# A change to a kernel

A Trainium2 kernel in raw Bass. Each change is traced through the code before it is run; then its result is given, and at the end why.

## The inputs

From the reference program:

~~~python
kernel_name = 'mk_adaln_d1_jaxref_r4_bd0e4c'
~~~

The reference program's inputs, by name, type and shape:

~~~text
L0_attn_hidden_states: float32 [4, 1024, 256]
L0_attn_Wq: float32 [256, 256]
L0_attn_Wk: float32 [256, 256]
L0_attn_Wv: float32 [256, 256]
L0_attn_Wg: float32 [256, 256]
L0_attn_Wo: float32 [256, 256]
L0_attn_lepe_w: float32 [256, 1, 5]
L0_attn_lepe_b: float32 [256]
L0_ffn_router_weight: float32 [32, 256]
L0_ffn_e_score_bias: float32 [32]
L0_ffn_gate_up_proj: float32 [32, 256, 256]
L0_ffn_down_proj: float32 [32, 256, 128]
L0_ffn_shared_gate_w: float32 [256, 256]
L0_ffn_shared_up_w: float32 [256, 256]
L0_ffn_shared_down_w: float32 [256, 256]
L0_c: float32 [4, 256]
L0_wmod: float32 [256, 1536]
~~~

## The kernel

This version passes the check below. Parts that the changes do not touch are left out, as marked.

~~~python
from contextlib import ExitStack
import numpy as np
import concourse.bass as bass
from concourse import mybir
F32 = mybir.dt.float32
I32 = mybir.dt.int32
U32 = mybir.dt.uint32
ALU = mybir.AluOpType
ACT = mybir.ActivationFunctionType
AX_X = mybir.AxisListType.X
PE, DVE, ACTE = mybir.EngineType.PE, mybir.EngineType.DVE, mybir.EngineType.Activation
P = 128
B, S, D = 4, 1024, 256
H, DK = 8, 32
HW = DK // 2
C = D // P
HC = H // C
VW = P + 2
TILES = S // P
HALF = 512
HALVES = S // HALF
TPH = HALF // P
PAIRS = TILES // 2
# ... lines 24 to 26 left out
PAD = TAPS // 2
E, I, TOPK = 32, 128, 6
# ... lines 29 to 37 left out
REGION = T + P
# ... lines 39 to 48 left out
PART = TPH
PARTS = NT // PART
ORDER = [0, 1, PARTS - 2, PARTS - 1] + list(range(2, PARTS - 2))
BEFORE = 4
LAST = list(range(BEFORE, PARTS))
TAIL = [i for pair in zip(LAST, range(BEFORE)) for i in pair]
FULL = (T - S) * TOPK // P - E
assert FULL == BLOCKS // 2 and FULL % UNROLL == 0
def adaln_block_kernel(nc, x, w_q, w_k, w_v, w_g, w_o, lepe_w, lepe_b, w_router, e_bias, w_experts,
                       w_sg, w_su, w_sd, c_t, w_mod, rope_dim, consts, rank_consts, out):
    ctx = ExitStack()
    with ctx:
# ... lines 61 to 69 left out
        ps_narrow = psum("ps_narrow", [P, 2, 512])
        ps_wide = psum("ps_wide", [P, 2, 2, 512])
        ps_kv = psum("ps_kv", [P, C, 512])
# ... lines 73 to 75 left out
        ident = cst[:, 0:P]
# ... lines 77 to 81 left out
        before = rcst[:, 0:P]
# ... lines 83 to 96 left out
        arena = sb("arena", [P, ARENA])
# ... lines 98 to 121 left out
        vt = take(C, S + 2 * PAD)
        k_sb = take(TILES, D)
# ... lines 124 to 134 left out
        num = take(HALVES, C, HALF)
        qt = take(C, S)
# ... lines 137 to 141 left out
        vsum = take(C)
        kvm = take(C, P)
        ksm = take(C, HC)
        rden = take(P)
# ... lines 146 to 155 left out
        h2 = take(TILES, D)
        rden_x = take(TILES, P, overlay=h2_at + TILES * D // 2, rows_=TILES * H)
# ... lines 158 to 210 left out
        spare_v, spare_a = sb("spare_v", [P, 1]), sb("spare_a", [P, 4])
# ... lines 212 to 232 left out
        s_kvt, s_kvc = sem("s_v_turned"), sem("s_v_copied")
        s_ropet, s_rope = sem("s_rope_turned"), sem("s_rope_copied")
        s_qkp, s_vp, s_gp = sem("s_qk_projected"), sem("s_vt_projected"), sem("s_g_projected")
        s_qk, s_qkread, s_vt, s_g = sem("s_qk_rotated"), sem("s_qk_read"), sem("s_vt_copied"), sem("s_g_copied")
        s_vsum = sem("s_v_summed")
        s_kv = sem("s_kv_summed")
        s_kvm = sem("s_kv_masked")
        s_den, s_rden = sem("s_den_summed"), sem("s_rden")
        s_rdt, s_rdx = sem("s_rden_turned"), sem("s_rden_spread")
        s_num, s_numc = sem("s_num_summed"), sem("s_num_copied")
        s_rdb = sem("s_rden_broadcast")
# ... lines 244 to 252 left out
        s_tap, s_hrow = sem("s_first_tap"), sem("s_rows_copied")
# ... lines 254 to 292 left out
        def _(sp):
            sp.dma_start(x2[:, 0:TILES, :], x_v[0]).then_inc(s_x_first, 16)
            for dst, src in MOD_LOADS:
                sp.dma_start(dst, src).then_inc(s_w_mod, 16)
            for dst, src in PROJ_LOADS:
                sp.dma_start(dst, src).then_inc(s_w_proj, 16)
            for dst, src in LOADS:
                sp.dma_start(dst, src).then_inc(s_w, 16)
# ... lines 301 to 304 left out
            def keep_h2(b):
                sp.wait_ge(s_h2t, (b + 1) * PAIRS)
                for hf in range(HALVES):
                    sp.dma_start(h2_cols[b * HALVES + hf], h2t[:, :, hf * HALF:(hf + 1) * HALF]).then_inc(s_stored, 16)
            for dst, src in SHARED_LOADS:
                sp.dma_start(dst, src).then_inc(s_shared_in, 16)
# ... lines 311 to 314 left out
            sp.wait_ge(s_stored, 16 + 16 * (B - 1) * HALVES)
            sp.wait_ge(s_gp, B * HALVES)
            load_h2(0)
            load_h2(1)
            sp.wait_ge(s_kv, B)
# ... lines 320 to 322 left out
            sp.wait_ge(s_x2, B * HALVES)
# ... lines 324 to 328 left out
            def write_padding(e):
                first = sp.value_load(pad_at[0:1, e:e + 1], min_val=0, max_val=E * REGION - P)
                sp.dma_start(rows[bass.ds(first, P), :], pad_row[:]).then_inc(s_pad, 16)
# ... lines 332 to 364 left out
            for n in range(PARTS):
                if n >= FIN:
                    sp.wait_ge(s_res, n - FIN + 1)
                first = ORDER[TAIL[n]] * PART * P
                for k in BY_PE + BY_DVE:
                    sp.dma_start(fin[n % FIN][k], outs[k * T + first:k * T + first + PART * P, :].rearrange(
                        "(t p) d -> p t d", p=P)).then_inc(s_fin_pe[n] if k in BY_PE else s_fin[n], 16)
        @block.gpsimd
        def _(pool):
# ... lines 374 to 380 left out
            for b in range(B):
                pool.wait_ge(s_slot, b + 2)
                pool.wait_ge(s_hrow, 1 + (b + 1) * PAIRS)
# ... lines 384 to 391 left out
                                             oob_is_err=False).then_inc(s_put[u], 16)
                n = AHEAD + j // EVERY
                if j % EVERY == EVERY - 1 and n < TILES * TOPK:
                    scatter_row(B - 1, n)
        @block.scalar
        def _(act):
# ... lines 398 to 403 stand in the diff
                at_norm = slice(SECOND_AT * TILES, (SECOND_AT + 1) * TILES) if norm else slice(
                    FIRST_AT[b] * TILES, (FIRST_AT[b] + 1) * TILES)
                neg_mean, squares = neg_means[:, at_norm], sq[:, at_norm]
                for t in range(TILES):
                    if norm == 1 and t % TPH == 0:
                        act.wait_ge(s_x2, b * HALVES + t // TPH + 1)
                        alone(t // TPH)
                    elif t == 0:
                        alone(0)
                    last = nc.scalar.activation(dump[:, t:t + 1, :], x2[:, b * TILES + t:b * TILES + t + 1, :], ACT.Identity,
                                                scale=-1.0 / D, accum_out=neg_mean[:, t:t + 1])
                last.then_inc(s_means[norm], 1)
                act.wait_ge(s_means[norm], b + 1)
                alone(2)
                for t in range(TILES):
                    last = nc.scalar.activation(dump[:, t:t + 1, :], x2[:, b * TILES + t:b * TILES + t + 1, :], ACT.Square,
                                                bias=neg_mean[:, t:t + 1], accum_out=squares[:, t:t + 1])
                last.then_inc(s_squares[norm], 1)
            def shared_silu(i):
                act.wait_ge(s_sg, i + 1)
                nc.scalar.activation(mid[i], ps_wide[:, 0], ACT.Silu).then_inc(s_sgs, 1)
# ... lines 425 to 428 left out
            def second_norm(b):
                act.wait_ge(s_rs, b + 3)
                scaled(h2, b, SECOND_AT, s_xhat2)
            def scaled(to, b, at_norm, done):
                for t in range(TILES):
                    col = slice(at_norm * TILES + t, at_norm * TILES + t + 1)
                    last = nc.scalar.activation(to[:, t:t + 1, :], x2[:, b * TILES + t:b * TILES + t + 1, :], ACT.Identity,
                                                bias=shifts[:, col], scale=rs_y[:, col])
                    if t % 2:
                        last.then_inc(done, 1)
            act.wait_ge(s_x_first, 16)
            norm_sums(0, 0, lepe_rows)
            first_norm(0)
            def body(b, front, back, follows):
                def copy_h1(b, p):
# ... lines 444 to 456 stand in the diff
                        last = nc.scalar.activation(vt[:, c, PAD + hf * HALF:PAD + (hf + 1) * HALF], ps_wide[:, slot, c],
                                                    ACT.Identity, accum_out=vsum_h[:, c, hf:hf + 1])
                    last.then_inc(s_vt, 1)
                def copy_g(hf, slot):
                    act.wait_ge(s_gp, b * HALVES + hf + 1)
                    nc.scalar.copy(gt[:, :, hf * HALF:(hf + 1) * HALF], ps_wide[:, slot]).then_inc(s_g, 1)
                if isinstance(b, int) and b == 0:
                    act.wait_ge(s_ropet, 1)
                    for i in range(2):
                        last = nc.scalar.copy(rope_rows[:, i], ps_wide[:, i].rearrange("p a (t n) -> p (a t) n", n=P)[:, :, 0:HW])
                    last.then_inc(s_rope, 1)
                    act.wait_ge(s_bcol, 1)
                    for p in range(PAIRS):
                        copy_h1(0, p)
                a = b - 1
                def first_tap():
                    act.wait_ge(s_vt, b * HALVES + HALVES)
                    for c in range(C):
                        last = nc.scalar.activation(lepe[:, c], vt[:, c, 0:S], ACT.Identity, bias=lb[:, c:c + 1],
                                                    scale=lw[:, c, 0:1])
                    last.then_inc(s_tap, 1)
                def copy_h2(p):
                    if p == 0:
                        act.wait_ge(s_stored, 16 + a * (16 * HALVES))
                        act.wait_ge(s_bcol, 2)
# ... lines 482 to 488 stand in the diff
                    act.wait_ge(s_lgm, b)
                    nc.scalar.activation(prob, logit, ACT.Exp).then_inc(s_exp, 1)
                def copy_rows(p):
                    if p == 0 and a >= 2:
                        act.wait_ge(s_scat[a - 2], 16 * TILES * TOPK)
# ... lines 494 to 499 stand in the diff
                if not front:
                    shared_silu(0)
                    shared_silu(1)
                if front:
# ... lines 504 to 514 stand in the diff
                    first_tap()
                    act.wait_ge(s_squares[0], 2)
                    norm_sums(0, 2, hrow_even[:, :, 0:D])
                if back:
                    for p in range(PAIRS):
# ... lines 520 to 550 stand in the diff
            def copy_block(j, u, early):
                act.wait_ge(s_xbt, j + 1)
                if not early:
                    act.wait_ge(s_gu, j - 1)
                nc.scalar.copy(xbt[:, u % 2, :], ps_narrow[:, u % 2, 0:C * P]).then_inc(s_xbc, 1)
            def silu(j, u, early):
# ... lines 557 to 559 left out
                nc.scalar.activation(hsil[:, u % 2, :], ps_wide[:, 0, u % 2, 0:P], ACT.Silu).then_inc(s_hs, 1)
# ... lines 561 to 565 left out
            def steps(g, first, last):
                for u in range(UNROLL):
                    j = g * UNROLL + u
                    if not (last and u == UNROLL - 1):
                        copy_block(j + 1, u + 1, first and u == 0)
                    if not (last and u >= UNROLL - 3):
                        copy_weights(j + 3, u + 3, first and u == 0)
                    silu(j, u, first and u < 2)
# ... lines 574 to 602 left out
        def _(pe):
            mm = nc.tensor.matmul
# ... lines 605 to 627 left out
            def second_columns():
                for m in range(2 * C):
                    for c in range(C):
                        first = 3 * D + m * P
# ... lines 632 to 640 left out
            def shared_gate(i):
# ... lines 642 to 645 left out
                else:
                    pe.wait_ge(s_shared_in, 16 * len(SHARED_LOADS))
                    pe.wait_ge(s_x2, B * HALVES - 1)
                shared(wsg, i, 0, s_sg)
            def shared_up(i):
                if i:
                    pe.wait_ge(s_sm, i)
                else:
                    pe.wait_ge(s_x2, B * HALVES)
                shared(wsu, i, 1, s_su)
            def shared_down(i):
# ... lines 657 to 659 left out
                for t in range(PART):
                    for c in range(C):
                        last = mm(ps_kv[:, t // 2, (t % 2) * D:(t % 2 + 1) * D], mid[i][:, c, t * P:(t + 1) * P],
                                  wsd[:, c, :], start=(c == 0), stop=(c == C - 1))
                last.then_inc(s_sd, 1)
            def shared_down_onto(i, into):
                pe.wait_ge(s_sm, i + 1)
                for t in range(PART):
                    for c in range(C):
                        last = mm(into[:, t // 2, (t % 2) * D:(t % 2 + 1) * D], mid[i][:, c, t * P:(t + 1) * P],
                                  wsd[:, c, :], start=False, stop=(t % 2 == 1 and c == C - 1))
                return last
            def count(late_half, ps):
                pe.wait_ge(s_slot, B + late_half)
                last = mm(ps[0:E, 1, 0:1], seen[:, 0, :], ones[:, 0:1], start=True, stop=True)
                if late_half:
                    last = mm(ps[0:1, 1, E:2 * E], ones[:, 0:1], seen[:, 0, :], start=True, stop=True)
                last.then_inc(s_cnt, 1)
            def starts(late_half, ps):
                pe.wait_ge(s_nb, late_half + 1)
                mm(ps[0:E, 1, 1:2], before[0:E, 0:E], ecol[:, 4 * late_half:4 * late_half + 1], start=True,
                   stop=True).then_inc(s_end, 1)
            def find(late_half, ps):
                pe.wait_ge(s_cmp, late_half + 1)
                mm(ps[0:1, 1, P:P + FULL], ones[0:E, 0:1], ended, start=True, stop=True)
                if late_half:
                    mm(ps[0:1, 1, 2 * P:2 * P + FULL], ecol[:, 3:4], ended, start=True, stop=False)
                    last = mm(ps[0:1, 1, 2 * P:2 * P + FULL], ecol[:, 6:7], started, start=False, stop=True)
                else:
                    last = mm(ps[0:1, 1, 2 * P:2 * P + FULL], ecol[:, 0:1], ended, start=True, stop=True)
                last.then_inc(s_find, 1)
            def body(b, front, back, follows):
                a = b - 1
                def turn(src, ready, done, first, p):
# ... lines 694 to 700 stand in the diff
                    for i in range(TPH):
# ... lines 702 to 708 stand in the diff
                        pe.wait_ge(s_h2t, a * PAIRS + p - 1)
                    elif front:
                        pe.wait_ge(s_h1, b * PAIRS + 3 + p)
                    turn(h2, s_xhat2, s_tr2, a * PAIRS, p)
                def turn_rows(p):
                    if p == 1:
                        pe.wait_ge(s_lgm, b)
                    elif p >= 2:
                        pe.wait_ge(s_hrow, 1 + a * PAIRS + p - 1)
                    for i in range(2):
                        tok = slice((2 * p + i) * P, (2 * p + i + 1) * P)
                        for c in range(C):
                            last = nc.tensor.transpose(ps_narrow[:, (p + 1) % 2, i * D + c * P:i * D + (c + 1) * P],
                                                       h2t[:, c, tok], ident)
                    last.then_inc(s_rowt, 1)
                def project_rows(w, lhs, hf, slot, done):
                    for i in range(TPH):
                        for c in range(C):
                            first = (hf * TPH + i) * P
                            last = mm(ps_wide[:, slot, i // 2, (i % 2) * D:(i % 2 + 1) * D], lhs[:, c, first:first + P],
                                      w[:, c, :], start=(c == 0), stop=(c == C - 1))
                    last.then_inc(done, 1)
                def project(w, rhs, hf, slot, done):
                    for m in range(C):
                        for c in range(C):
                            last = mm(ps_wide[:, slot, m], w[:, c, m * P:(m + 1) * P], rhs[:, c, hf * HALF:(hf + 1) * HALF],
                                      start=(c == 0), stop=(c == C - 1))
                    last.then_inc(done, 1)
                def among_logits(w, rhs, hf, slot, done):
                    for i in range(PAIRS):
                        m, c = i // C, i % C
                        wide = mm(ps_wide[:, slot, m], w[:, c, m * P:(m + 1) * P], rhs[:, c, hf * HALF:(hf + 1) * HALF],
                                  start=(c == 0), stop=(c == C - 1))
                        pe.wait_ge(s_h2t, a * PAIRS + PAIRS)
                        for t in (2 * i, 2 * i + 1):
                            for d in range(C):
                                last = mm(ps_narrow[:, 0, t * E:(t + 1) * E], h2t[:, d, t * P:(t + 1) * P], wr[:, d, :],
# ... lines 746 to 748 left out
                def project_out(hf):
                    for i in range(TPH):
                        t = hf * TPH + i
                        for c in range(C):
                            last = mm(ps_wide[:, hf, i // 2, (i % 2) * D:(i % 2 + 1) * D], num[:, hf, c, i * P:(i + 1) * P],
                                      wo_g[:, c, :], start=(c == 0), stop=(c == C - 1))
                    last.then_inc(s_wo, 1)
                def rank():
                    pe.wait_ge(s_mask, b)
                    pe.wait_ge(s_hrow, 1 + a * PAIRS + 3)
                    mm(ps_narrow[:, 1, 0:TILES * E], before, mask, start=True, stop=False)
                    mm(ps_narrow[:, 1, 0:TILES * E], ones, seen[:, 0:TILES, :], start=False, stop=True).then_inc(s_rank, 1)
                def numerator(hf, m):
                    mm(ps_kv[:, m] if hf else ps_wide[:, 1, m], kvm[:, m, :], qt[:, m, hf * HALF:(hf + 1) * HALF],
                       start=True, stop=True).then_inc(s_num, 1)
                def broadcast(hf):
                    for m in range(C):
                        last = mm(ps_wide[:, hf, m], head_rows[:, m * P:(m + 1) * P],
# ... lines 767 to 773 stand in the diff
                    if p >= 2:
                        pe.wait_ge(s_h1, (b + 1) * PAIRS + p - 1)
                    turn(xhat, s_xhat, s_tr, (b + 1) * PAIRS, p)
                first = b == 0
                hurry, tabled = front and back, front and back and not follows
                if front:
                    if first:
                        pe.wait_ge(s_bcol, 1)
                        for p in range(PAIRS):
# ... lines 783 to 785 left out
                    pe.wait_ge(s_h1, b * PAIRS + 2)
                    if first:
                        pe.wait_ge(s_rope, 1)
                    else:
                        pe.wait_ge(s_x2, b * HALVES - 1)
                    project(wq, h1t, 0, 0, s_qkp)
                    if not first:
                        pe.wait_ge(s_x2, b * HALVES)
                    project_rows(wk, h1t, 0, 1, s_qkp)
                    if first:
                        mod_rows(0)
                    pe.wait_ge(s_qkread, b * 4 + 1)
                    project(wv, h1t, 0, 0, s_vp)
                    pe.wait_ge(s_h1, b * PAIRS + 4)
                    pe.wait_ge(s_qkread, b * 4 + 2)
                    project(wv, h1t, 1, 1, s_vp)
# ... lines 802 to 810 stand in the diff
                    pe.wait_ge(s_g, b * HALVES + 1)
                    project_rows(wk, h1t, 1, 0, s_qkp)
                    if first:
                        mod_rows(2)
                    if back:
                        turn_h2(2)
                        turn_h2(3)
                    pe.wait_ge(s_qkread, b * 4 + 3)
                    if back:
# ... lines 820 to 824 left out
                if not front:
                    shared_gate(0)
                    shared_up(0)
                    shared_gate(1)
                    shared_down(0)
                    pe.wait_ge(s_rdx, b)
                    pe.wait_ge(s_taken, b)
                    pe.wait_ge(s_table, 1)
                    for p in range(PAIRS):
# ... lines 834 to 852 stand in the diff
                    shared_up(2)
                if front:
                    if first:
                        pe.wait_ge(s_mod_row, B)
                    pe.wait_ge(s_kvc, (b + 1) * HALVES)
                    pe.wait_ge(s_qk, b * 4 + 4)
                    for c in range(C):
                        for t in range(TILES):
                            last = mm(ps_kv[:, c, 0:P + 1], k_sb[:, t, c * P:(c + 1) * P], v_sb[:, t, c, 0:P + 1],
# ... lines 862 to 884 stand in the diff
                    broadcast(0)
                    pe.wait_ge(s_numc, b * HALVES + 1)
                    broadcast(1)
                    if follows:
                        turn_next(1)
                    if tabled:
                        count(0, ps_narrow)
                        starts(0, ps_narrow)
                    pe.wait_ge(s_wg, b + 1)
                    pe.wait_ge(s_o, b * HALVES + 1)
                    project_out(0)
                    if tabled:
                        find(0, ps_narrow)
                    if follows:
                        turn_next(2)
                        turn_next(3)
                    pe.wait_ge(s_o, b * HALVES + 2)
# ... lines 902 to 910 left out
            def turn_block(j, n, u, early):
# ... lines 912 to 914 left out
                for c in range(C):
                    last = nc.tensor.transpose(ps_narrow[:, u % 2, c * P:(c + 1) * P], xb[:, u, c * P:(c + 1) * P], ident)
                last.then_inc(s_xbt, 1)
            def gate_up(j, u, early):
# ... lines 919 to 922 left out
                for half in range(2):
                    for c in range(C):
                        first = c * 2 * I + half * I
                        last = mm(ps_wide[:, 0, u % 2, half * P:(half + 1) * P], wgu[:, u % 4, first:first + I],
                                  xbt[:, u % 2, c * P:(c + 1) * P], start=(c == 0), stop=(c == C - 1))
                last.then_inc(s_gu, 1)
            def down(j, e, u, early):
# ... lines 930 to 932 left out
                mm(ps_wide[:, 1, u % 2, 0:D], hmid[:, u % 2, :], wall[:, bass.ds(e, 1), DOWN:DOWN + D],
                   start=True, stop=True).then_inc(s_y, 1)
            def steps(g, first, last):
                for u in range(UNROLL):
                    j = g * UNROLL + u
                    if not (last and u == UNROLL - 1):
                        turn_block(j + 1, g * LAPS + (u + 1) // BUF, (u + 1) % BUF, first and u == 0)
# ... lines 940 to 980 left out
        def _(dve):
            v = nc.vector
            linked = [0]
            def link(ins):
                ins.then_inc(s_link, 1)
                linked[0] += 1
                dve.wait_ge(s_link, linked[0])
# ... lines 988 to 999 left out
            v.memset(spare_a[:], 0.0).then_inc(s_spare, 1)
# ... lines 1001 to 1005 left out
            v.memset(rden, 0.0).then_inc(s_taken, 1)
            v.memset(vt[:, :, 0:PAD], 0.0)
            v.memset(vt[:, :, PAD + S:PAD + S + PAD], 0.0)
            v.memset(v_sb[:, :, :, P:VW], 1.0).then_inc(s_hrow, 1)
# ... lines 1010 to 1012 left out
            v.tensor_copy(sc_b, sc.rearrange("p c b -> p (c b)")[:, :, None].to_broadcast([P, C * B, P])).then_inc(s_cond_spread, 1)
            dve.wait_ge(s_mod_sums, 1)
            v.tensor_copy(mod_col[:, 0:C, :], ps_narrow[:, 0, 0:C * B].rearrange("p (m b) -> p m b", b=B))
            v.tensor_scalar(mod_col[:, C:2 * C, :], ps_narrow[:, 0, C * B:2 * C * B].rearrange("p (m b) -> p m b", b=B),
                            1.0, None, ALU.add).then_inc(s_bcol, 1)
            dve.wait_ge(s_w, WAIT_W)
            v.tensor_scalar(pad_row[:, D + E:ROW], pad_no.to_broadcast([P, E]), float(OUT_ROWS - T), None,
                            ALU.add).then_inc(s_pad_row, 1)
            v.tensor_scalar(tok, tok0, -float(T), None, ALU.add)
            dve.wait_ge(s_w_proj, WAIT_PROJ)
            def mod_rows(b):
                dve.wait_ge(s_mod_sums, b + 2)
                for i in range(2):
                    src = ps_kv[:, i, 0:D]
# ... lines 1027 to 1036 left out
            def second_columns():
# ... lines 1038 to 1040 left out
                v.tensor_scalar(mod_col[:, 3 * C:4 * C, :], sums[:, C:2 * C], 1.0, None, ALU.add).then_inc(s_bcol, 1)
            def gate_of(n):
                return mod_row[:, n * PART // TILES, 1:2, :].to_broadcast([P, PART, D])
            def shared_mid(i):
                dve.wait_ge(s_sgs, i + 1)
                dve.wait_ge(s_su, i + 1)
                v.tensor_tensor(mid[i], mid[i], ps_wide[:, 1], ALU.mult).then_inc(s_sm, 1)
            def shared_add(i):
# ... lines 1049 to 1052 left out
                v.tensor_tensor(part, part, by_tile, ALU.add).then_inc(s_sx, 1)
            def body(b, front, back, follows):
                a = b - 1
                def rotate_rows(hf, slot, n):
                    tiles = slice(hf * TPH, (hf + 1) * TPH)
                    k_rows = ps_wide[:, slot].rearrange("p a (t g n) -> p (a t) g n", t=2, n=HW)
                    for to, i in ((straight, 0), (turned, 1)):
                        last = v.tensor_tensor(to.rearrange("p a (t g n) -> p (a t) g n", t=2, n=HW), k_rows,
                                               rope_rows[:, i, tiles, None, :].to_broadcast([P, TPH, 2 * H, HW]), ALU.mult)
                    last.then_inc(s_qkread, 1)
                    dve.wait_ge(s_qkread, b * 4 + n)
                    in_rows = [to.rearrange("p a (t h c n) -> p (a t) h c n", t=2, h=2, c=C) for to in (straight, turned)]
                    out_rows = k_sb[:, tiles, :].rearrange("p t (c h n) -> p t h c n", c=C, h=2)
                    v.tensor_tensor(out_rows[:, :, 0], in_rows[0][:, :, 0], in_rows[1][:, :, 1], ALU.subtract)
                    v.tensor_tensor(out_rows[:, :, 1], in_rows[0][:, :, 1], in_rows[1][:, :, 0], ALU.add).then_inc(s_qk, 1)
                def rotate(hf, slot, n):
                    is_q = n % 2
                    cols = slice(hf * HALF, (hf + 1) * HALF)
# ... lines 1071 to 1073 left out
                    else:
                        dve.wait_ge(s_tr, b * PAIRS + PAIRS)
# ... lines 1076 to 1078 left out
                    v.tensor_tensor(straight, ps_wide[:, slot], rdim[:, 0:1, cols].to_broadcast([P, C, HALF]), ALU.mult)
                    v.tensor_tensor(turned, ps_wide[:, slot], rdim[:, 1:2, cols].to_broadcast([P, C, HALF]),
                                    ALU.mult).then_inc(s_qkread, 1)
                    dve.wait_ge(s_qkread, b * 4 + n)
                    for c in range(C):
                        of_chunk = slice(c * HC * HW, (c + 1) * HC * HW)
                        v.tensor_tensor(qt[0:P // 2, c, cols], straight[of_chunk, 0], turned[of_chunk, 1], ALU.subtract)
                        last = v.tensor_tensor(qt[P // 2:P, c, cols], straight[of_chunk, 1], turned[of_chunk, 0], ALU.add)
                    last.then_inc(s_qk, 1)
                def add_o(hf):
                    dve.wait_ge(s_wo, b * HALVES + hf + 1)
                    part = x2[:, bass.ds(b * TILES + hf * TPH, TPH), :]
                    v.tensor_tensor(part, part, ps_wide[:, hf].rearrange("p a (t d) -> p (a t) d", d=D), ALU.add).then_inc(s_x2, 1)
                def softmax():
                    dve.wait_ge(s_lg, b)
                    lg = ps_narrow[:, 0, 0:TILES * E].rearrange("p (t e) -> p t e", e=E)
                    link(v.tensor_reduce(mx, lg, AX_X, ALU.max))
                    v.tensor_tensor(logit, lg, mx[:, :, None].to_broadcast(wide), ALU.subtract).then_inc(s_lgm, 1)
                def choose():
                    dve.wait_ge(s_exp, b)
                    link(v.tensor_reduce(psm, prob, AX_X, ALU.add))
                    link(v.reciprocal(psm, psm))
                    link(v.tensor_tensor(prob, prob, psm[:, :, None].to_broadcast(wide), ALU.mult))
                    link(v.tensor_tensor(score[:, :, 0:E], prob, ebias[:, None, :].to_broadcast(wide), ALU.add))
                    alone()
                    for t in range(TILES):
# ... lines 1105 to 1116 stand in the diff
                        if t < TILES - 1:
                            link(last)
                    last.then_inc(s_mask, 1)
                def take_ranks():
                    dve.wait_ge(s_rank, b)
                    v.tensor_tensor(comb, ps_narrow[:, 1, 0:TILES * E].rearrange("p (t e) -> p t e", e=E),
                                    base1[:, None, :].to_broadcast(wide), ALU.add).then_inc(s_taken, 1)
                    dve.wait_ge(s_taken, b + 1)
                    link(v.tensor_tensor(comb, comb, mask, ALU.mult))
                def slots():
                    if a >= 2:
                        dve.wait_ge(s_scat[a - 2], 16 * TILES * TOPK)
                    hrow, slot_i = hrows[a % 2], slots_i[a % 2]
                    v.tensor_copy(seen[:, 0, :], seen[:, TILES, :])
                    for t in range(TILES):
                        last = v.max(slot8[:, t, :], comb[:, t, :])
                    link(last)
                    v.tensor_scalar(slot_i[:, :, 0:TOPK], slot8[:, :, 0:TOPK], -1.0, None, ALU.add)
                    link(v.tensor_tensor(comb, prob, mask, ALU.mult))
                    link(v.tensor_reduce(psm, comb, AX_X, ALU.add))
                    link(v.tensor_scalar(psm, psm, NORM_MIN, None, ALU.max))
                    link(v.reciprocal(psm, psm))
                    v.tensor_tensor(hrow[:, :, D:D + E], comb, psm[:, :, None].to_broadcast(wide), ALU.mult)
                    link(v.tensor_tensor_scan(planes.rearrange("p t e -> p (t e)"), not_first.rearrange("p t e -> p (t e)"),
                                              mask.rearrange("p t e -> p (t e)"), 0.0, ALU.mult, ALU.add))
                    link(v.scalar_tensor_tensor(hrow[:, :, D + E:ROW], planes, float(T), tok[:, :, None].to_broadcast(wide),
                                                ALU.mult, ALU.add))
                    v.tensor_scalar(tok, tok, float(S), None, ALU.add).then_inc(s_slot, 1)
                def convolve(taps):
                    for j in taps:
                        for c in range(C):
                            last = v.scalar_tensor_tensor(lepe[:, c], vt[:, c, j:j + S], lw[:, c, j:j + 1], lepe[:, c],
                                                          ALU.mult, ALU.add)
                        if j < TAPS - 1:
                            link(last)
                        else:
                            last.then_inc(s_conv, 1)
                def mask_kv():
                    dve.wait_ge(s_kv, b + 1)
                    for c in range(C):
                        v.tensor_tensor(kvm[:, c], ps_kv[:, c, 0:P], kv_mask, ALU.mult)
                        last = v.tensor_scalar(ksm[:, c], den_mask, ps_kv[:, c, P:P + 1], None, ALU.mult)
                    last.then_inc(s_kvm, 1)
# ... lines 1160 to 1170 stand in the diff
                    dve.wait_ge(s_numc, b * HALVES + hf + 1)
                    dve.wait_ge(s_rdb, b * HALVES + hf + 1)
                    v.tensor_tensor(num[:, hf], num[:, hf], ps_wide[:, hf], ALU.mult).then_inc(s_rdread, 1)
                    dve.wait_ge(s_rdread, b * HALVES + hf + 1)
                    if hf == 0:
                        dve.wait_ge(s_conv, b + 1)
                    link(v.tensor_tensor(num[:, hf], num[:, hf], lepe[:, :, cols], ALU.add))
                    if hf == 0:
                        dve.wait_ge(s_g, b * HALVES + HALVES)
                    v.tensor_tensor(num[:, hf], num[:, hf], gt[:, :, cols], ALU.mult).then_inc(s_o, 1)
                def gate_projection():
                    v.tensor_tensor(wo_g, wo, mod_row[:, b:b + 1, 0, :].to_broadcast([P, C, D]), ALU.mult).then_inc(s_wg, 1)
                def sum_v():
                    dve.wait_ge(s_tap, b + 1)
                    v.tensor_tensor(vsum, vsum_h[:, :, 0], vsum_h[:, :, 1], ALU.add).then_inc(s_vsum, 1)
                wide = [P, TILES, E]
                first = b == 0
                hurry, tabled = front and back, front and back and not follows
                if first:
# ... lines 1190 to 1200 left out
                    convolve(range(1, 2))
                    mask_kv()
# ... lines 1203 to 1205 left out
                    convolve(range(2, 3))
                    spread_rden()
                    convolve(range(3, TAPS))
                elif hurry:
                    rotate(0, 0, 1)
                    rotate(0, 1, 2)
                    dve.wait_ge(s_squares[1], b)
                    if follows:
                        dve.wait_ge(s_squares[0], b + 2)
                    inverse_roots(SECOND_AT - (b == 1), SECOND_AT + 1 + (b == 2))
                    gate_projection()
                    sum_v()
# ... lines 1218 to 1233 stand in the diff
                    dve.wait_ge(s_squares[1], b)
                    inverse_roots(SECOND_AT, SECOND_AT + 1)
                    shared_add(0)
                    softmax()
                    shared_mid(1)
                    choose()
                    take_ranks()
                    slots()
                if front:
# ... lines 1243 to 1248 stand in the diff
                        make_table(0, ps_narrow)
                    add_o(1)
            def count_blocks(late_half, ps):
                dve.wait_ge(s_cnt, late_half + 1)
                ei = ecol_i[:, 2 * late_half:2 * late_half + 2]
                if late_half:
                    link(v.tensor_tensor(pad_f[:], ps[0:1, 1, E:2 * E], base1[0:1, :], ALU.add))
                    v.tensor_scalar(pad_at[:], pad_f[:], -1.0, None, ALU.add).then_inc(s_table, 1)
                link(v.tensor_scalar(ei[:, 0:1], ps[0:E, 1, 0:1], float(P - 1 if late_half else 0), None, ALU.add))
# ... lines 1258 to 1263 left out
            def compare_blocks(late_half, ps):
                dve.wait_ge(s_end, late_half + 1)
                if late_half:
                    link(v.tensor_copy(ecol[:, 7:8], ps[0:E, 1, 1:2]))
                    link(v.tensor_tensor(ecol[:, 5:6], ecol[:, 7:8], ecol[:, 4:5], ALU.add))
                    v.tensor_scalar(started, block_no, ecol[:, 7:8], None, ALU.is_ge)
                    v.tensor_scalar(ended, block_no, ecol[:, 5:6], None, ALU.is_ge).then_inc(s_cmp, 1)
                else:
                    link(v.tensor_tensor(ecol[:, 1:2], ps[0:E, 1, 1:2], ecol[:, 0:1], ALU.add))
                    link(v.tensor_scalar(ecol[:, 2:3], ps[0:E, 1, 1:2], -1.0, float(FULL), ALU.mult, ALU.add))
# ... lines 1274 to 1277 left out
            def make_table(late_half, ps):
                dve.wait_ge(s_find, late_half + 1)
                tab_f, to = tab_of[late_half], slice(late_half * FULL, (late_half + 1) * FULL)
                f_e, f_before = ps[0:1, 1, P:P + FULL], ps[0:1, 1, 2 * P:2 * P + FULL]
                v.tensor_scalar(table[:, 0, to], f_e, float(E - 1), None, ALU.min)
                link(v.scalar_tensor_tensor(tab_f[:, 0, :], f_before, -1.0, block_no[0:1, :], ALU.mult, ALU.add))
                link(v.tensor_scalar(tab_f[:, 1, :], tab_f[:, 0, :], float(P), None, ALU.mult))
                link(v.scalar_tensor_tensor(tab_f[:, 2, :], f_e, float(REGION), tab_f[:, 1, :], ALU.mult, ALU.add))
                v.tensor_scalar(table[:, 1, to], tab_f[:, 2, :], float(E * REGION), None, ALU.min).then_inc(s_table, 1)
            rounds(dve, body)
            def middle(j, u, early):
# ... lines 1289 to 1291 left out
                v.tensor_tensor(hmid[:, u % 2, :], hsil[:, u % 2, :], ps_wide[:, 0, u % 2, P:2 * P], ALU.mult).then_inc(s_hm, 1)
            def weigh(j, e, n, u):
# ... lines 1294 to 1297 left out
                v.tensor_scalar(yb[:, u % BUF, :], ps_wide[:, 1, u % 2, 0:D], xb[:, u % BUF, bass.ds(e + D, 1)], None,
                                ALU.mult).then_inc(s_yc, 1)
            def steps(g, first, last):
                expert = {}
                if not first:
# ... lines 1303 to 1328 left out
            def finish(n):
# ... lines 1330 to 1335 left out
                v.tensor_tensor(f[0], f[0], summed[n % 2][:].rearrange("p a (t d) -> p (a t) d", d=D), ALU.add).then_inc(s_read, 1)
                dve.wait_ge(s_read, n + 1)
                link(v.tensor_tensor(f[0], f[0], gate_of(ORDER[TAIL[n]]), ALU.mult))
                v.tensor_tensor(part, part, f[0], ALU.add).then_inc(s_res, 1)
# ... lines 1340 to 1398 left out
~~~

## The check

Each version is built for the chip and then run in the instruction-level simulator with its race detector on. The run must end, and the outputs must be finite and agree with the reference within bounds. A version can fail by a data race, a semaphore race, a deadlock, NaN or inf, wrong values, a read of memory that it has not written, or a refusal by the build. The simulator fills memory that was never written with NaN and refuses most reads of bytes that still belong to an earlier tile.

## Change 1, to the kernel above

~~~diff
--- before.py
+++ after.py
@@ -398,6 +398,7 @@
             act.wait_ge(s_spare, 1)
             act.wait_ge(s_w_mod, WAIT_MOD)
             nc.scalar.activation(sc, ct, ACT.Silu).then_inc(s_cond, 1)
+            nc.scalar.activation(spare_a[:, 1:2], spare_a[:, 3:4], ACT.Exp)
             def alone(n):
                 nc.scalar.copy(spare_a[:, n:n + 1], spare_a[:, 3:4])
             def norm_sums(norm, b, dump):
@@ -444,13 +445,14 @@
                     act.wait_ge(s_tr, b * PAIRS + p + 1)
                     for c in range(C):
                         last = nc.scalar.activation(h1t[:, c, p * 2 * P:(p + 1) * 2 * P],
-                                                    ps_narrow[:, (p + 1) % 2, c * 2 * P:(c + 1) * 2 * P], ACT.Identity,
+                                                    ps_narrow[:, p % 2, c * 2 * P:(c + 1) * 2 * P], ACT.Identity,
                                                     bias=mod_col[:, c, b:b + 1], scale=mod_col[:, C + c, b:b + 1])
                     last.then_inc(s_h1, 1)
                 def copy_v(hf):
                     act.wait_ge(s_kvt, b * HALVES + hf + 1)
+                    src = ps_kv[:] if b else ps_wide[:, hf]
                     nc.scalar.copy(v_sb[:, hf * TPH:(hf + 1) * TPH, :, 0:P],
-                                   ps_wide[:, hf].rearrange("p a (t c n) -> p (a t) c n", c=C, n=P)).then_inc(s_kvc, 1)
+                                   src.rearrange("p a (t c n) -> p (a t) c n", c=C, n=P)).then_inc(s_kvc, 1)
                 def copy_vt(hf, slot):
                     act.wait_ge(s_vp, b * HALVES + hf + 1)
                     for c in range(C):
@@ -482,7 +484,7 @@
                     act.wait_ge(s_tr2, a * PAIRS + p + 1)
                     for c in range(C):
                         last = nc.scalar.activation(h2t[:, c, p * 2 * P:(p + 1) * 2 * P],
-                                                    ps_narrow[:, (p + 1) % 2, c * 2 * P:(c + 1) * 2 * P], ACT.Identity,
+                                                    ps_narrow[:, p % 2, c * 2 * P:(c + 1) * 2 * P], ACT.Identity,
                                                     bias=mod_col[:, 2 * C + c, a:a + 1], scale=mod_col[:, 3 * C + c, a:a + 1])
                     last.then_inc(s_h2t, 1)
                 def exponentials():
@@ -494,6 +496,12 @@
                     act.wait_ge(s_rowt, a * PAIRS + p + 1)
                     nc.scalar.copy(hrows[a % 2][:, 2 * p:2 * p + 2, 0:D],
                                    ps_narrow[:, (p + 1) % 2].rearrange("p (t d) -> p t d", d=D)).then_inc(s_hrow, 1)
+                def copy_num(hf):
+                    for m in range(C):
+                        act.wait_ge(s_num, (b * HALVES + hf) * C + m + 1)
+                        src = ps_kv[:, m] if hf else ps_wide[:, 1, m]
+                        last = nc.scalar.activation(num[:, hf, m], src, ACT.Identity, bias=vsum[:, m:m + 1])
+                    last.then_inc(s_numc, 1)
                 if back:
                     act.wait_ge(s_squares[0], min(b + 2, B))
                     norm_sums(1, a, h2)
@@ -504,11 +512,13 @@
                     copy_vt(0, 0)
                     copy_vt(1, 1)
                     if back:
+                        copy_v(0)
                         first_tap()
+                    copy_g(0, 0)
                 if back:
                     second_norm(a)
-                if front:
-                    copy_g(0, 0)
+                    if front:
+                        copy_v(1)
                 if follows and not back:
                     act.wait_ge(s_x_rest, 16 * (B - 1))
                     norm_sums(0, 1, hrow_even[:, :, 0:D])
@@ -520,31 +530,31 @@
                         copy_h2(p)
                 if front:
                     copy_g(1, 1)
-                    copy_v(0)
+                    if not back:
+                        copy_v(0)
+                        copy_v(1)
                 if back:
                     exponentials()
                     copy_rows(0)
-                if front:
-                    copy_v(1)
-                if back:
-                    for p in range(1, PAIRS):
-                        copy_rows(p)
+                    copy_rows(1)
                 if follows:
                     first_norm(b + 1)
+                if front:
+                    act.wait_ge(s_vsum, b + 1)
+                    copy_num(0)
+                if back:
+                    copy_rows(2)
+                    copy_rows(3)
+                if front:
+                    copy_num(1)
+                if follows:
+                    copy_h1(b + 1, 0)
+                    copy_h1(b + 1, 1)
                     if back and b + 2 < B:
                         act.wait_ge(s_kv, b + 1)
                         norm_sums(0, b + 2, k_sb)
-                if front:
-                    act.wait_ge(s_vsum, b + 1)
-                    for hf in range(HALVES):
-                        for m in range(C):
-                            act.wait_ge(s_num, (b * HALVES + hf) * C + m + 1)
-                            src = ps_kv[:, m] if hf else ps_wide[:, 1, m]
-                            last = nc.scalar.activation(num[:, hf, m], src, ACT.Identity, bias=vsum[:, m:m + 1])
-                        last.then_inc(s_numc, 1)
-                if follows:
-                    for p in range(PAIRS):
-                        copy_h1(b + 1, p)
+                    copy_h1(b + 1, 2)
+                    copy_h1(b + 1, 3)
             rounds(act, body)
             for i in range(2, BEFORE):
                 shared_silu(i)
@@ -694,7 +704,7 @@
                     pe.wait_ge(ready, first + p + 1)
                     for i in range(2):
                         for c in range(C):
-                            last = nc.tensor.transpose(ps_narrow[:, (p + 1) % 2, c * 2 * P + i * P:c * 2 * P + (i + 1) * P],
+                            last = nc.tensor.transpose(ps_narrow[:, p % 2, c * 2 * P + i * P:c * 2 * P + (i + 1) * P],
                                                        src[:, 2 * p + i, c * P:(c + 1) * P], ident)
                     last.then_inc(done, 1)
                 def turn_v(hf):
@@ -702,7 +712,8 @@
                         cols = slice(PAD + (hf * TPH + i) * P, PAD + (hf * TPH + i + 1) * P)
                         for c in range(C):
                             at_col = (i % 2) * D + c * P
-                            last = nc.tensor.transpose(ps_wide[:, hf, i // 2, at_col:at_col + P], vt[:, c, cols], ident)
+                            to = ps_kv[:, i // 2] if b else ps_wide[:, hf, i // 2]
+                            last = nc.tensor.transpose(to[:, at_col:at_col + P], vt[:, c, cols], ident)
                     last.then_inc(s_kvt, 1)
                 def turn_h2(p):
                     if p >= 2:
@@ -767,7 +778,9 @@
                                   rden_x[:, hf * TPH:(hf + 1) * TPH, :], start=True, stop=True)
                     last.then_inc(s_rdb, 1)
                 def turn_next(p):
-                    if p == 0:
+                    if p == 0 and back:
+                        pe.wait_ge(s_hrow, 1 + a * PAIRS + 4)
+                    if p == 1:
                         pe.wait_ge(s_taken, b + 1)
                         if first:
                             pe.wait_ge(s_bcol, 2)
@@ -802,9 +815,15 @@
                     if first:
                         mod_rows(1)
                     pe.wait_ge(s_vt, b * HALVES + 1)
+                    if back:
+                        pe.wait_ge(s_numc, b * HALVES)
+                        turn_v(0)
                     project(wg, h1t, 0, 0, s_gp)
                     pe.wait_ge(s_vt, b * HALVES + 2)
                     project(wq, h1t, 1, 1, s_qkp)
+                    if back:
+                        pe.wait_ge(s_kvc, b * HALVES + 1)
+                        turn_v(1)
                     if back:
                         turn_h2(0)
                         turn_h2(1)
@@ -834,19 +853,15 @@
                         turn_h2(p)
                     pe.wait_ge(s_sm, 1)
                     among_logits(wsu, shared_in[1], 0, 1, s_su)
-                if back:
-                    turn_rows(0)
-                if front:
-                    pe.wait_ge(s_qkread, b * 4 + 4)
-                    pe.wait_ge(s_vt, b * HALVES + 2)
+                if first:
+                    pe.wait_ge(s_qkread, 4)
+                    pe.wait_ge(s_vt, HALVES)
                     turn_v(0)
-                    pe.wait_ge(s_g, b * HALVES + 2)
+                    pe.wait_ge(s_g, HALVES)
                     turn_v(1)
-                if back:
-                    turn_rows(1)
-                    turn_rows(2)
                 if not front:
-                    turn_rows(3)
+                    for p in range(PAIRS):
+                        turn_rows(p)
                     shared_gate(2)
                     shared_down(1)
                     rank()
@@ -862,23 +877,26 @@
                                       start=(t == 0), stop=(t == TILES - 1))
                     last.then_inc(s_kv, 1)
                     if back:
-                        turn_rows(3)
+                        turn_rows(0)
+                        turn_rows(1)
                     pe.wait_ge(s_kvm, b + 1)
-                    if back:
-                        pe.wait_ge(s_hrow, 1 + a * PAIRS + 4)
+                    pe.wait_ge(s_g, b * HALVES + HALVES)
                     for t in range(TILES):
                         if t % TPH == 0:
                             numerator(0, t // TPH)
                         for c in range(C):
-                            last = mm(ps_narrow[:, 0, t * H + c * HC:t * H + (c + 1) * HC], qt[:, c, t * P:(t + 1) * P],
+                            last = mm(ps_wide[:, 0, 0, t * H + c * HC:t * H + (c + 1) * HC], qt[:, c, t * P:(t + 1) * P],
                                       ksm[:, c, :], start=True, stop=True)
                     last.then_inc(s_den, 1)
+                    if back:
+                        turn_rows(2)
+                        turn_rows(3)
                     numerator(1, 0)
                     if back:
                         rank()
                     numerator(1, 1)
                     pe.wait_ge(s_rden, b + 1)
-                    nc.tensor.transpose(ps_narrow[:, 0, 0:P], rden, ident).then_inc(s_rdt, 1)
+                    nc.tensor.transpose(ps_wide[:, 0, 1, 0:P], rden, ident).then_inc(s_rdt, 1)
                     if follows:
                         turn_next(0)
                     pe.wait_ge(s_rdx, b + 1)
@@ -1105,12 +1123,12 @@
                         last = v.max(top8[:, t, :], score[:, t, 0:E])
                     link(last)
                     link(v.memset(top8[:, :, TOPK:8], SENTINEL))
+                    if hurry:
+                        mask_kv()
                     alone()
                     for t in range(TILES):
                         last = v.match_replace(left[:, t, :], top8[:, t, :], score[:, t, :], MARK)
                     link(last)
-                    if hurry:
-                        mask_kv()
                     link(v.tensor_scalar(mask, left[:, :, 0:E], MARK, None, ALU.is_equal))
                     for t in range(TILES):
                         last = v.tensor_tensor(seen[:, t + 1, :], seen[:, t, :], mask[:, t, :], ALU.add)
@@ -1160,11 +1178,11 @@
                 def invert_den():
                     dve.wait_ge(s_den, b + 1)
                     den = rden[:, 0:TILES * H]
-                    link(v.tensor_scalar(den, ps_narrow[:, 0, 0:TILES * H], float(S), None, ALU.add))
+                    link(v.tensor_scalar(den, ps_wide[:, 0, 0, 0:TILES * H], float(S), None, ALU.add))
                     v.reciprocal(den, den).then_inc(s_rden, 1)
                 def spread_rden():
                     dve.wait_ge(s_rdt, b + 1)
-                    v.tensor_tensor(rden_x, ps_narrow[0:TILES * H, 0:1, 0:P].to_broadcast([TILES * H, TILES, P]),
+                    v.tensor_tensor(rden_x, ps_wide[0:TILES * H, 0, 1:2, 0:P].to_broadcast([TILES * H, TILES, P]),
                                     tile_mask[:, :, None].to_broadcast([TILES * H, TILES, P]), ALU.mult).then_inc(s_rdx, 1)
                 def gate_o(hf):
                     cols = slice(hf * HALF, (hf + 1) * HALF)
@@ -1218,16 +1236,15 @@
                     convolve(range(1, 2))
                     rotate(1, 1, 3)
                     rotate(1, 0, 4)
-                    convolve(range(2, 3))
+                    convolve(range(2, 4))
                     softmax()
-                    convolve(range(3, 4))
                     choose()
                     convolve(range(4, TAPS))
                     invert_den()
                     take_ranks()
                     spread_rden()
-                    slots()
                     if tabled:
+                        slots()
                         count_blocks(0, ps_narrow)
                 else:
                     shared_mid(0)
@@ -1243,6 +1260,8 @@
                     gate_o(0)
                     if tabled:
                         compare_blocks(0, ps_narrow)
+                    elif hurry:
+                        slots()
                     gate_o(1)
                     add_o(0)
                     if tabled:
~~~

### Trace

1. The hunks in order.
- ACT: one extra `Exp` into `spare_a[:, 1:2]`.
- `copy_h1`, `copy_h2` and `turn` move from `ps_narrow` bank `(p + 1) % 2` to `p % 2`.
- `copy_v` and `turn_v` use `ps_kv` when `b` is nonzero.
- `copy_num` is split out. ACT reorders `copy_v`, `copy_g`, `copy_rows`, `copy_num`, `copy_h1`, and moves `norm_sums(0, b + 2, k_sb)` between `copy_h1(b + 1, 1)` and `copy_h1(b + 1, 2)`.
- PE: `turn_next` waits change, `turn_v` comes early, `turn_rows` late. The denominators and the turned `rden` go to `ps_wide[:, 0, 0]` and `ps_wide[:, 0, 1]`.
- DVE: `mask_kv` comes earlier in `choose`, the taps regroup, `slots` comes after `gate_o(0)` unless tabled.

2. The extra `Exp`. It reads column 3, set by the memset that increments `s_spare`, and `act.wait_ge(s_spare, 1)` precedes it. Column 1 is scratch for `alone`. The input is 0, so the output is 1 and finite. This closes.

3. V through `ps_kv`, b = 1. Is the old content still needed when `turn_v(0)` writes? `pe.wait_ge(s_numc, b * HALVES)` is 2, so both numerator copies of round 0 are done, and those include the reads of `ps_kv[:, m]`. DVE's `mask_kv` read ended before `s_kvm` 1, which PE passed in round 0. `vt` half 0 is covered by `s_vt` 3. `turn_v(1)` waits for `s_kvc` 3, which is `copy_v(0)`. The k-v sums wait for `s_kvc` 4. Shapes: `ps_kv` is [P, 2, 512] and splits into (2·2, 2, 128), the same as the old half of `ps_wide`. Tile i lands in bank i // 2, column (i % 2)·256 + c·128. This closes.

4. Does the early V pair deadlock? ACT runs `copy_vt(0)`, `copy_vt(1)`, `copy_v(0)`, `first_tap`, `copy_g(0,0)`, `second_norm`, `copy_v(1)`. PE issues `turn_v(0)`, the g projection, q half 1, then `turn_v(1)`, then `turn_h2(0)`. `copy_v(0)` needs only `turn_v(0)`; `copy_g` needs only the g projection. `second_norm` needs DVE's roots, which need `s_squares[1]` from the head of the ACT body. No cycle is visible.

5. `ps_narrow` banks, b = 1. `turn_h2(0..3)` use banks 0, 1, 0, 1, and the waits `s_h1` +3 and +4 match the last h1 pairs in banks 0 and 1. Logits sit in bank 0, after all of `s_h2t`. `turn_rows(0)` takes bank 1; `turn_rows(1)` takes bank 0 after `s_lgm`; rows 2 and 3 wait for the copies of rows 0 and 1. `rank` in bank 1 waits for `s_hrow` through row pair 2. `turn_next(0)` in bank 0 waits for the fourth row copy; `turn_next(1)` in bank 1 waits for `s_taken` b+1, the read of the ranks. At b = 0 the bank used by `second_columns` is in left-out lines, so whether `turn_next(0)` needs `s_bcol` 2 cannot be settled.

6. Denominators in `ps_wide[:, 0, 0]`. Its last content is k half 1, read by DVE; `s_qk` b·4+4 is waited for before the k-v sums. The numerators in slot 1 wait for `s_g` b·2+2. `invert_den` reads bank (0, 0) while later PE work touches `ps_kv`, `ps_narrow` and slot 1. The `rden` transpose goes to bank (0, 1), and `broadcast(0)` waits for `s_rdx` b+1, after `spread_rden`. The slice `ps_wide[0:TILES * H, 0, 1:2, 0:P]` is [64, 1, 128], which broadcasts. This closes.

7. Rows and numerators on ACT. `copy_num(0)` waits for `numerator(0, 0..1)`, which PE issues before `turn_rows(2)`. `turn_rows(2)` needs row copy 0, already done on ACT. `copy_rows(2)`, `copy_rows(3)` then release `rank`; `copy_num(1)` follows. `mask_kv` inside `choose` waits for `s_kv`, issued before any `turn_rows`. `choose` waits for `s_exp`, which precedes `copy_rows(0)` on ACT. No cycle.

8. The moved dump into `k_sb`. It runs only for b = 1 (`back and b + 2 < B`). ACT order at the end of round 1 is now `copy_h1(2, 0)`, `copy_h1(2, 1)`, `act.wait_ge(s_kv, 2)`, `norm_sums(0, 3, k_sb)`, `copy_h1(2, 2)`, `copy_h1(2, 3)`. The two loops of `norm_sums` write `k_sb[:, t:t + 1, :]`, t = 0..7. `s_kv` 2 orders the dump after round 1's reads. What orders it before round 2's k writes?

9. Follow round 2. PE waits for `s_h1` 2·4+2 = 10. That is satisfied by `copy_h1(2, 1)`, immediately before the dump. It then runs `project(wq, h1t, 0, 0)` after `s_x2` 3 and `project_rows(wk, h1t, 0, 1)` after `s_x2` 4. `s_x2` 4 is `add_o(1)`, reached through `s_wo`, `s_o` and `s_numc` 4; `copy_num(1)` also precedes the dump on ACT. In the old order `copy_num` came after the dump, so `s_numc` carried the ordering; that link is gone.

10. DVE in round 2 executes `rotate(0, 0, 1)`, then `rotate(0, 1, 2)`, whose `rotate_rows` writes `k_sb[:, 0:4, :]` through `out_rows`. Its printed waits are `s_qkread` and, in one branch, `s_tr` 2·4+4 = 12. `s_tr` 12 is `turn_next(3)`, which needs `s_h1` 10 and xhat only, both before the dump. `dve.wait_ge(s_squares[0], b + 2)` equals 4 and would cover the dump, but it stands after both rotations. `s_h1` 12 is waited for by PE only ahead of `project(wv, h1t, 1, 1)`, after the k projection has been issued.

11. So ACT's writes of `k_sb` tiles 0..3 and DVE's writes of the same bytes have no printed ordering. The overview page of the Trainium skill says engines run in parallel and synchronise only through semaphores. Six lines of `rotate` are left out and could hold a further wait. The chain that served before went through `s_numc`, and no rotate line is changed by the diff. A late dump would also overwrite rotated keys with normalisation scratch.

12. `slots` after `gate_o(0)`: `seen` was read by `rank`, finished before `s_taken`; `comb` and `mask` are still current, and the next `choose` is a round later. For b = 3 `slots` stays before `count_blocks`. `vsum` and the convolution keep their links. This closes.

13. Forecast: the first fault is the unordered pair of writes to `k_sb` between round 1's moved `norm_sums(0, 3, k_sb)` on ACT and round 2's first `rotate_rows` on DVE, a data race. The reservations are the left-out lines of `rotate` and the bank of `second_columns`; a problem in the latter would also be a data race.

Verdict before the run: it fails with a data race (chance of passing: 21 in 100).

### Result

The version failed with a data race.

~~~text
RaceCondition: Single-core race (core 0)
WRITE(arena) without proper synchronization with prior op WRITE(arena) which is Activation instruction #181, but this WRITE is only synchronized with Activation instructions through #170.
Prior Instruction I-3757 : ACT Activation out=[dt.float32@arena_set+6152:[[40448, 128], [1, 256]], dt.float32@arena_set+31416:[[40448, 128], [1, 1]]] in=[dt.float32@x2_set+6144:[[8192, 128], [1, 256]], dt.float32@arena_set+31384:[[40448, 128], [1, 1]], 1, 0] func=ActivationFunctionType.Square 
Current Instruction I-11931 : DVE TensorTensor wait:S[s_qk_read]>=10 out=[dt.float32@arena_set+6152:[[40448, 128], [128, 8], [1, 64]]] in=[dt.float32@arena_set+11844:[[40448, 128], [256, 4], [1, 128]], dt.float32@arena_set+10948:[[40448, 128], [256, 4], [1, 128]]] op=AluOpType.subtract 
~~~

## Trying a fix

Steps 8 to 11 already found this. The Activation side is the `Square` of x2 tile 24 (6144 / 256), batch 3's first, into `k_sb` at 6152; the DVE subtract at 6152 waits for `s_qk_read` 10, 2·4+2, so it is `rotate(0, 1, 2)` of round 2. It needs `s_squares[0]` 4 first.

~~~diff
--- before.py
+++ after.py
@@ -1227,8 +1227,8 @@
                 elif hurry:
                     rotate(0, 0, 1)
+                    if follows:
+                        dve.wait_ge(s_squares[0], b + 2)
                     rotate(0, 1, 2)
                     dve.wait_ge(s_squares[1], b)
-                    if follows:
-                        dve.wait_ge(s_squares[0], b + 2)
                     inverse_roots(SECOND_AT - (b == 1), SECOND_AT + 1 + (b == 2))
                     gate_projection()
~~~

The last `Square` of the dump raises `s_squares[0]` to 4, so every dump write precedes both later key rotations of round 2. In round 1 the count 3 comes from round 0. The dump waits only for `s_kv` 2 and Activation's own means, so DVE waiting earlier closes no cycle. Round 3 follows no dump. The left-out bank of `second_columns` and the later rounds of the reordered stages remain the risk. Chance of passing: 85 in 100.

The patched version passed the check.

The run confirms that the moved wait orders the dump before round 2's key rotations; it tests no other place for the wait. It was not run on a chip. The patch cures the fault and keeps every reordering of change 1. It gives up the overlap of the dump with `rotate(0, 1, 2)` in round 2, including the two products that raise `s_qkread` to 10 and do not write `k_sb`. `project(wv, h1t, 1, 1)` waits for those products, but it already waited for `s_h1` 12, which comes behind the dump. Moving the dump ahead of `copy_h1(b + 1, 0)` would be another place to mend.

## Why change 1 failed

The deciding rule, from the overview page of the Trainium skill, is that engines run in parallel and synchronise only through semaphores. Before the change, the dump preceded round 1's `copy_num` and every `copy_h1(2, p)`, so two semaphores carried its order to the key rotation: `s_numc`, which DVE itself waits for in round 1's `gate_o(0)` and `gate_o(1)`, and `s_h1`, through PE. On a chip a late dump could overwrite rotated keys (not run).

The trace in hindsight. Steps 8 to 11 decided it, with the right pair. Step 10's "waited for by PE only ahead of `project(wv, h1t, 1, 1)`" is false: `turn_h2(1)` also waits for `s_h1` 2·4+3+1 = 12, though later still. Step 7's "`copy_rows(2)`, `copy_rows(3)` then release `rank`" is false: `rank` needs only three row copies; the fourth releases `turn_next(0)`. Step 6's "Its last content is k half 1" fails in round 0, where `turn_v(0)` fills slot 0 afterwards; the `s_kvc` wait closes that. Its "slot 1" beside `invert_den` is also false: the numerators there are issued before `s_den`, and PE next writes slot 1 in `broadcast(1)`, after `s_rden`. Steps 9 and 11 omit `s_h1` 10 as the other old link.

"Through #170" settles the doubt over the left-out `rotate` lines. Counting back from #181, `alone(2)` is 180, the eight Identities are 179 to 172, `alone(0)` is 171 and the last op of `copy_h1(2, 1)` is 170, so no left-out wait covered the dump. The doubt over `second_columns` shows no failure in the patched version, which leaves those lines unchanged.

To carry over. When a scratch write is moved past copies on the same engine, check which semaphore values other engines formerly took from work behind it, and whether the scratch buffer's next user on another engine still waits, directly or through other engines, for the last scratch write or for a compute instruction or drain issued after it on the same engine.
